# Reordered start-up and first group (coefficient, projection and value stages), and the last two groups' normalisation moved from the Vector engine to the Scalar engine

A Trainium2 kernel in raw Bass, reviewed for correctness before it was run.

## The reference

~~~python
import numpy as np
import jax
import jax.numpy as jnp
def _softmax(x, axis=-1):
    return jax.nn.softmax(x, axis=axis)
def _gelu(x):
    return jax.nn.gelu(x, approximate=True)
def _silu(x):
    return jax.nn.silu(x)
def _sigmoid(x):
    return jax.nn.sigmoid(x)
def _layernorm(x, axis=-1, eps=1e-05):
    m = jnp.mean(x, axis=axis, keepdims=True)
    v = jnp.var(x, axis=axis, keepdims=True)
    return (x - m) / jnp.sqrt(v + eps)
def _scatter_add(tgt, idx, src, axis=0):
    return tgt.at[idx].add(src)
def _segment_sum(src, seg, n):
    return jax.ops.segment_sum(src, seg, n)
kernel_name = 'mk_adj_resnorm_d1_adj_r2_e5d22d'
def setup_inputs(seed: int=0):
    np.random.seed(seed)
    _w = jnp.asarray
    def _rec_inputs():
        import jax
        import jax.numpy as jnp
        _gk = jax.random.key(seed)
        x = 0.0002141 + 1 * jax.random.normal(jax.random.fold_in(_gk, 1), (128, 64, 384), jnp.float32)
        _a = jax.random.bernoulli(jax.random.fold_in(_gk, 2), 0.125, (128, 64, 64))
        _a = jnp.logical_or(_a, jnp.swapaxes(_a, -1, -2))
        _a = jnp.logical_or(_a, jnp.eye(64, dtype=bool))
        adj = _a.astype(jnp.int32)
        return (x, adj)
    x, adj = _rec_inputs()
    def _L0_gnn_setup():
        import jax, jax.numpy as jnp
        import numpy as np
        B, S, HID, DEP, DS, NTYPES = (8, 128, 384, 64, 384, 45)
        NEG = -1000000000.0
        key = jax.random.key(seed)
        ks = jax.random.split(key, 10)
        sc = lambda fan_in: 1.0 / np.sqrt(fan_in)
        return {'h': jax.random.normal(ks[0], (B, S, HID), dtype=jnp.float32), 'dep_type_matrix': jax.random.randint(ks[1], (B, S, S), 0, NTYPES), 'dep_emb_table': jax.random.normal(ks[2], (NTYPES, DEP), dtype=jnp.float32), 'W1_w': jax.random.normal(ks[3], (HID + DEP, DS), dtype=jnp.float32) * sc(HID + DEP), 'W1_b': jnp.zeros((DS,), dtype=jnp.float32), 'W2_w': jax.random.normal(ks[4], (HID + DEP, DS), dtype=jnp.float32) * sc(HID + DEP), 'W2_b': jnp.zeros((DS,), dtype=jnp.float32), 'gcn_w': jax.random.normal(ks[5], (HID, HID), dtype=jnp.float32) * sc(HID), 'gcn_b': jnp.zeros((HID,), dtype=jnp.float32), 'Wo_w': jax.random.normal(ks[6], (DS, HID), dtype=jnp.float32) * sc(DS), 'Wo_b': jnp.zeros((HID,), dtype=jnp.float32)}
    _L0_gnn_all = _L0_gnn_setup()
    _L0_gnn_in = {k: v for k, v in _L0_gnn_all.items() if k in ('dep_emb_table', 'W1_w', 'W1_b', 'W2_w', 'W2_b', 'gcn_w', 'gcn_b', 'Wo_w', 'Wo_b')}
    del _L0_gnn_all
    return {'x': x, 'adj': adj, 'L0_gnn_dep_emb_table': _L0_gnn_in['dep_emb_table'], 'L0_gnn_W1_w': _L0_gnn_in['W1_w'], 'L0_gnn_W1_b': _L0_gnn_in['W1_b'], 'L0_gnn_W2_w': _L0_gnn_in['W2_w'], 'L0_gnn_W2_b': _L0_gnn_in['W2_b'], 'L0_gnn_gcn_w': _L0_gnn_in['gcn_w'], 'L0_gnn_gcn_b': _L0_gnn_in['gcn_b'], 'L0_gnn_Wo_w': _L0_gnn_in['Wo_w'], 'L0_gnn_Wo_b': _L0_gnn_in['Wo_b']}
def reference(x, adj, L0_gnn_dep_emb_table, L0_gnn_W1_w, L0_gnn_W1_b, L0_gnn_W2_w, L0_gnn_W2_b, L0_gnn_gcn_w, L0_gnn_gcn_b, L0_gnn_Wo_w, L0_gnn_Wo_b):
    import jax
    import jax.numpy as jnp
    def _L0_gnn_ref(h, dep_type_matrix, dep_emb_table, W1_w, W1_b, W2_w, W2_b, gcn_w, gcn_b, Wo_w, Wo_b):
        import jax, jax.numpy as jnp
        import numpy as np
        B, S, HID, DEP, DS, NTYPES = (8, 128, 384, 64, 384, 45)
        NEG = -1000000000.0
        adj = dep_type_matrix != 0
        dep_emb = dep_emb_table[dep_type_matrix]
        hi_t = jnp.einsum('bid,de->bie', h, W1_w[:HID])[:, :, None, :] + jnp.einsum('bijd,de->bije', dep_emb, W1_w[HID:]) + W1_b
        hj_t = jnp.einsum('bjd,de->bje', h, W2_w[:HID])[:, None, :, :] + jnp.einsum('bijd,de->bije', dep_emb, W2_w[HID:]) + W2_b
        relevance = jnp.sum(hi_t * hj_t, axis=-1)
        masked = jnp.where(adj, relevance, NEG)
        A = jax.nn.softmax(masked, axis=2)
        h_syn = h
        for _ in range(1):
            aggregated = jnp.einsum('bij,bjd->bid', A, h_syn)
            h_syn = jax.nn.relu(aggregated @ gcn_w + gcn_b)
        return h_syn @ Wo_w + Wo_b
    x = _layernorm(x + _L0_gnn_ref(x, adj, L0_gnn_dep_emb_table, L0_gnn_W1_w, L0_gnn_W1_b, L0_gnn_W2_w, L0_gnn_W2_b, L0_gnn_gcn_w, L0_gnn_gcn_b, L0_gnn_Wo_w, L0_gnn_Wo_b), axis=-1)
    return x
_drawn_inputs = setup_inputs
def setup_inputs(seed=0):
    import zlib
    import numpy as np
    out = dict(_drawn_inputs(seed))
    spreads = {'L0_gnn_W1_b': (0.0, 0.1),
     'L0_gnn_W2_b': (0.0, 0.1),
     'L0_gnn_gcn_b': (0.0, 0.1),
     'L0_gnn_Wo_b': (0.0, 0.1)}
    factors = {}
    for name, (base, spread) in spreads.items():
        noise = np.random.default_rng([zlib.crc32(name.encode()), seed]).standard_normal(out[name].shape)
        drawn = base * np.exp(spread * noise) if base else spread * noise
        out[name] = jnp.asarray(drawn.astype(out[name].dtype))
    for name, factor in factors.items():
        out[name] = (out[name] * factor).astype(out[name].dtype)
    return out
~~~

## The kernel before

This version passed the check below.

Parts that the change does not touch are left out, as marked.

~~~python
from contextlib import ExitStack
import concourse.bass as bass
from concourse import mybir
F32 = mybir.dt.float32
F32R = mybir.dt.float32r
I32 = mybir.dt.int32
ALU = mybir.AluOpType
ACT = mybir.ActivationFunctionType
AX_X = mybir.AxisListType.X
AX_XY = mybir.AxisListType.XY
P = 128
NEG = 1.0e9
EPS = 1e-5
WARM_UP = 2
def gnn_layernorm_kernel(nc, x, x_t, adj, adj_t, edge, biases, w1_t, w2_t, gcn_w, wo_w, wo_b, out):
    HID, TOKENS = x_t.shape
    NODES = adj.shape[2]
    EDIM, NTYPES = edge.shape[0], edge.shape[1] - 2 * HID
    C = HID // P
    PAIRS = 4
    GT = PAIRS * P
    GROUPS = TOKENS // GT
    HALVES = PAIRS // 2
    HW = HID + 2
# ... lines 25 to 34 left out
    with ExitStack() as ctx:
        def sb(name, shape, dt=F32):
            return ctx.enter_context(nc.sbuf_tensor(name, shape, dt))
        def sem(name):
            return ctx.enter_context(nc.semaphore(name))
# ... lines 40 to 78 left out
        hs_lo = sb("hs_lo", [P, C, GT], F32R)
        y_sb = sb("y_sb", [P, 2, PAIRS, HID])
        stats = sb("stats", [P, PAIRS, 6])
        mv = sb("mv", [P, PAIRS, 2])
        veps = sb("veps", [P, PAIRS])
        mhalf = sb("mhalf", [P, PAIRS])
        eps_sb = sb("eps_sb", [P, PAIRS])
        rstd = sb("rstd", [P, PAIRS])
        adj_max = sb("adj_max", [P, PAIRS, NODES], I32)
        row_max = sb("row_max", [P, 1])
        all_max = sb("all_max", [1, 1])
        general = sb("general", [1, 1], I32)
        kinds = sb("kinds", [P, NTYPES], I32)
        ones = sb("ones", [P, 1])
        c1_all = sb("c1_all", [P, C, NTYPES])
# ... lines 94 to 104 left out
        bank = [ctx.enter_context(nc.psum_tensor(f"bank{i}", [P, 512], F32)) for i in range(8)]
        PROJ_BANK = bank[0:3]
        VALUE_BANK = [bank[0], bank[1], bank[3], bank[2]]
        OUT_BANK = bank[3:7]
        MIX_BANK = bank[4:7]
        score = bank[7]
        M_BANK = bank[4:7]
        C_BANK = bank[2], bank[7]
# ... lines 113 to 168 left out
        added = sem("added")
        statd = sem("statd")
        aggrd = sem("aggrd")
        veps_ready = sem("veps_ready")
        rstd_ready = sem("rstd_ready")
        y_ready = sem("y_ready")
        kinds_ready = sem("kinds_ready")
        zero_ready = sem("zero_ready")
        c_all_mm = sem("c_all_mm")
        c_all_ready = sem("c_all_ready")
        c12_ready = sem("c12_ready")
        tables_mm = sem("tables_mm")
        tables_ready = sem("tables_ready")
# ... lines 182 to 208 left out
        def run(eng, body):
# ... lines 210 to 213 left out
            body(GROUPS - 1, 1, False, True)
        def half(g, slot):
            return g // 2 if isinstance(g, int) else (g - slot) // 2
        STORES = [HALVES * (GROUPS // 2), HALVES * (GROUPS // 2 - 1) + PAIRS]
        block = ctx.enter_context(nc.Block())
        @block.sync
        def _(sp):
            for slot in range(2):
                sp.sem_inc(stored[slot], 1)
            sp.dma_start(edge_sb[:], edge).then_inc(edge_loaded, 16)
            for c in range(C):
                sp.dma_start(w2t_sb[:, c, 0:HID], w2_t[c * P:(c + 1) * P]).then_inc(w12_loaded[c], 16)
# ... lines 226 to 234 left out
            sp.dma_start(x_sb[:, 0], x_rows[0]).then_inc(x_loaded[0], 16)
            def store(g, slot, h):
                qs = slice(2 * h, 2 * h + 2)
                sp.wait_ge(y_ready, HALVES * g + h + 1)
                sp.dma_start(out_rows[g][:, qs], y_sb[:, slot, qs]).then_inc(stored[slot], 16)
            sp.dma_start(x_sb[:, 1], x_rows[1]).then_inc(x_loaded[1], 16)
            with sp.Fori(0, (GROUPS - 2) // 2) as i:
                for par in (1, 0):
# ... lines 243 to 248 left out
                    sp.dma_start(adj_sb[:, 1 - par], adj_rows[g + 1]).then_inc(adj_loaded[1 - par], 16)
                    sp.wait_ge(added, PAIRS * g)
                    sp.dma_start(x_sb[:, 1 - par], x_rows[g + 1]).then_inc(x_loaded[1 - par], 16)
                    for h in range(HALVES):
                        store(g - 1, 1 - par, h)
            for h in range(HALVES):
                store(GROUPS - 2, 0, h)
            for q in range(PAIRS):
                sp.wait_ge(y_ready, HALVES * (GROUPS - 1) + q + 1)
                sp.dma_start(out_rows[GROUPS - 1][:, q], y_sb[:, 1, q]).then_inc(stored[1], 16)
            again = is_general(sp)
            for slot in range(2):
                sp.wait_ge(stored[slot], 1 + 16 * STORES[slot])
            with sp.If(again):
                sp.sem_inc(pair_stored, 1)
                with sp.Fori(0, TOKENS // P) as n:
# ... lines 265 to 269 left out
                    sp.wait_ge(pair_y_ready, n + 1)
                    sp.dma_start(out_pair[n], y_sb[:, 0, 0, :]).then_inc(pair_stored, 16)
                sp.wait_ge(pair_stored, 1 + 16 * (TOKENS // P))
        @block.tensor
        def _(pe):
            def three(acc, a_hi, a_lo, b_hi, b_lo, first, last):
                pe.matmul(acc, a_hi, b_hi, start=first, stop=False)
                pe.matmul(acc, a_hi, b_lo, start=False, stop=False)
                return pe.matmul(acc, a_lo, b_hi, start=False, stop=last)
            def proj(g, par, all_values=False):
                pe.wait_ge(xlo, g + 1)
                for f in range(C):
                    pe.wait_ge(hg_ready, PAIRS * (g + 1) if all_values and f == 2 else PAIRS * g + min(f + 1, 2))
                    fs = slice(f * P, (f + 1) * P)
                    for c in range(C):
                        mm = three(PROJ_BANK[f][:, 0:GT], m_hi[:, c, fs], m_lo[:, c, fs],
                                   xt_hi[:, par, c, :], xt_lo[:, par, c, :], c == 0, c == C - 1)
                    mm.then_inc(proj_mm, 1)
            def score_stage(g, par):
                pe.wait_ge(gt_ready, C * (g + 1))
                if not (isinstance(g, int) and g == 0):
                    pe.wait_ge(at_ready, g)
                for q in range(PAIRS):
                    for c in range(C):
                        for h in range(2):
                            ts = slice(q * P + h * NODES, q * P + (h + 1) * NODES)
                            mm = pe.matmul(score[h * NODES:(h + 1) * NODES, ts], gt_sb[:, c, ts],
                                           xt_sb[:, par, c, ts], start=(c == 0), stop=(c == C - 1))
                mm.then_inc(score_mm, 1)
            def value(g, par, q):
                if isinstance(g, int) and g == 0 and q < 2:
                    pe.wait_ge(xt0_lo, 1)
                else:
                    pe.wait_ge(xlo, g + 1)
                if q < 2:
                    if not isinstance(g, int) or g > 0:
                        pe.wait_ge(gt_ready, C * (g - 1) + q + 1)
                elif q == 2 and isinstance(g, int) and g == 1:
                    pe.wait_ge(hg_ready, 3)
                elif q == 3:
                    pe.wait_ge(gt_ready, C if isinstance(g, int) and g == 1 else C * (g + 1))
                ts = slice(q * P, (q + 1) * P)
                for c in range(C):
                    mm = three(VALUE_BANK[q][:, 0:HW], xt_hi[:, par, c, ts], xt_lo[:, par, c, ts],
                               gcn_hi[:, c, :], gcn_lo[:, c, :], c == 0, c == C - 1)
                mm.then_inc(value_mm, 1)
            def turn(g):
                pe.wait_ge(normed, 2 * (g + 1))
                for q in range(PAIRS):
                    mm = pe.transpose(score[:, q * P:(q + 1) * P], attn[:, q, :], ident[:])
                mm.then_inc(turn_mm, 1)
            def mix(g, par):
                pe.wait_ge(at_ready, g + 1)
                pe.wait_ge(hg_ready, PAIRS * (g + 1))
                for f in range(C):
                    if not (isinstance(g, int) and g == 0):
                        pe.wait_ge(added, PAIRS * (g - 1) + f + 2)
                    for q in range(PAIRS):
                        ts = slice(q * P, (q + 1) * P)
                        mm = pe.matmul(MIX_BANK[f][:, ts], hg_sb[:, par, q, f * P:(f + 1) * P], at_sb[:, ts],
                                       start=True, stop=True)
                    mm.then_inc(mix_mm, 1)
            def out_chunk(g, q, c):
                if c == 0:
                    if q > 0:
                        pe.wait_ge(hsr, C * g + q)
                    elif not (isinstance(g, int) and g == GROUPS - 1):
                        pe.wait_ge(hg_ready, PAIRS * (g + 1) + 3)
                ts = slice(q * P, (q + 1) * P)
                acc = OUT_BANK[q][:, 0:HID]
# ... lines 340 to 344 left out
                else:
                    pe.wait_ge(hslo, 2 * g + (1 if c == 0 else 2))
                mm = pe.matmul(acc, hs_lo[:, c, ts], wo_hi[:, c, :], start=False, stop=(c == C - 1))
                if c == C - 1:
                    mm.then_inc(out_mm, 1)
            pe.wait_ge(attn_zero, 1)
            for _ in range(WARM_UP):
                pe.matmul(OUT_BANK[0][:, 0:HID], attn[:, 0, :], attn[:, 0:C, :].rearrange("p q n -> p (q n)"),
                          start=True, stop=True)
            pe.wait_ge(edge_loaded, 16)
            for acc, w, done in ((C_BANK[1], w2e_sb, c2_mm), (C_BANK[0], w1e_sb, c1_mm)):
                for c in range(C):
                    mm = pe.matmul(acc[:, c:c + 1], w[:, c * P:(c + 1) * P], emb_sb[:, 1:2],
                                   start=True, stop=True)
                mm.then_inc(done, 1)
            pe.wait_ge(c2_ready, 1)
            for c in range(C):
                pe.wait_ge(w12_loaded[c], 32)
                for d in range(C):
                    mm = pe.matmul(M_BANK[d][:, 0:HID + 1], w1t_sb[:, c, d * P:(d + 1) * P], w2t_sb[:, c, :],
                                   start=(c == 0), stop=(c == C - 1))
                    if c == C - 1:
                        mm.then_inc(m_mm, 1)
            pe.wait_ge(c1_ready, 1)
            for d in range(C):
                for c in range(C):
                    pe.matmul(score[:, d:d + 1], w2t_sb[:, c, d * P:(d + 1) * P], c1_sb[:, c:c + 1],
                              start=(c == 0), stop=(c == C - 1))
            for c in range(C):
                mm = pe.matmul(score[:, C:C + 1], c1_sb[:, c:c + 1].to_broadcast([P, P]),
                               w2t_sb[:, c, HID:HID + 1], start=(c == 0), stop=(c == C - 1))
            mm.then_inc(rk_mm, 1)
            pe.wait_ge(gcn_lo_ready, 1 + C)
            for q in range(2):
                value(0, 0, q)
            pe.wait_ge(m_lo_ready, C)
            proj(0, 0)
            value(0, 0, 2)
            value(0, 0, 3)
            def body(g, par, first, last):
                score_stage(g, par)
                if first:
                    for q in range(3):
                        value(1, 1, q)
                    pe.wait_ge(ident_ready, 1)
                    pe.wait_ge(wo_lo_ready, 1)
                else:
                    for q in range(PAIRS):
                        for c in range(C):
                            out_chunk(g - 1, q, c)
                    if not last:
                        value(g + 1, 1 - par, 0)
                turn(g)
                if first:
                    value(1, 1, 3)
                elif not last:
                    value(g + 1, 1 - par, 1)
                mix(g, par)
                if not last:
                    proj(g + 1, 1 - par, all_values=first)
                if not first and not last:
                    value(g + 1, 1 - par, 2)
                    value(g + 1, 1 - par, 3)
            run(pe, body)
            for c in range(C):
                for q in range(2):
                    out_chunk(GROUPS - 1, q, c)
            for q in range(2, PAIRS):
                for c in range(C):
                    out_chunk(GROUPS - 1, q, c)
            pe.wait_ge(rowmax_ready, 1)
            pe.wait_ge(at_ready, GROUPS)
            pe.transpose(score[0:1, 0:P], row_max[:], ident[:]).then_inc(rowmax_mm, 1)
            with pe.If(is_general(pe)):
                for slot in range(2):
                    pe.wait_ge(stored[slot], 1 + 16 * STORES[slot])
                for n, w in enumerate((w1e_sb, w2e_sb)):
                    for c in range(C):
                        mm = pe.matmul(bank[n][:, c * NTYPES:(c + 1) * NTYPES], w[:, c * P:(c + 1) * P], emb_sb,
                                       start=True, stop=True)
                mm.then_inc(c_all_mm, 1)
                pe.wait_ge(c_all_ready, 1)
                pe.wait_ge(c12_ready, 1)
# ... lines 428 to 432 left out
                for c in range(C):
                    mm = pe.matmul(bank[4][:, 0:NTYPES], ones[:].to_broadcast([P, P]), c12_all[:, c, :],
                                   start=(c == 0), stop=(c == C - 1))
                mm.then_inc(tables_mm, 1)
                pe.wait_ge(tables_ready, 1)
                with pe.Fori(0, TOKENS // P) as n:
# ... lines 439 to 445 left out
                    for acc, table in ((bank[1][:, 0:HID], gcn_sb), (bank[2][:, 0:NTYPES], u_all),
                                       (bank[3][:, 0:NTYPES], r_all)):
                        for c in range(C):
                            mm = pe.matmul(acc, xt_sb[:, 0, c, 0:P], table[:, c, :], start=(c == 0), stop=(c == C - 1))
                    mm.then_inc(pair_x_mm, 1)
                    pe.wait_ge(pair_x_ready, n + 1)
                    for c in range(C):
                        pe.matmul(score[:, 0:P], gt_sb[:, c, 0:P], xt_sb[:, 0, c, 0:P], start=(c == 0), stop=False)
                    pe.wait_ge(pair_pick, 6 * n + 3)
                    pe.matmul(score[:, 0:P], pick_r[:], ident[:], start=False, stop=True).then_inc(pair_score_mm, 1)
                    pe.wait_ge(pair_attn, n + 1)
                    pe.transpose(score[:, P:2 * P], attn[:, 0, :], ident[:]).then_inc(pair_turn_mm, 1)
                    pe.wait_ge(pair_at_ready, n + 1)
                    for f in range(C):
                        mm = pe.matmul(bank[4][:, f * P:(f + 1) * P], hg_sb[:, 0, 0, f * P:(f + 1) * P],
                                       at_sb[:, 0:P], start=True, stop=True)
                    mm.then_inc(pair_mix_mm, 1)
                    pe.wait_ge(pair_hs_ready, n + 1)
                    for c in range(C):
                        mm = pe.matmul(bank[5][:, 0:HID], hs_sb[:, c, 0:P], wo_sb[:, c, :],
                                       start=(c == 0), stop=(c == C - 1))
                    mm.then_inc(pair_out_mm, 1)
        @block.scalar
        def _(act):
            act.dma_start(bias_sb[:], biases).then_inc(bias_loaded, 16)
            def split_x(g, slot):
                act.wait_ge(xt_loaded[slot], 16 * (half(g, slot) + 1))
                act.copy(xt_hi[:, slot], xt_sb[:, slot]).then_inc(xhi, 1)
            def project_out(g):
                for f in range(C):
                    act.wait_ge(proj_mm, C * g + f + 1)
                    act.activation(gt_sb[:, f, :], PROJ_BANK[f][:, 0:GT], ACT.Identity,
                                   bias=r_sb[:, f:f + 1]).then_inc(gt_ready, 1)
            act.wait_ge(xt0_loaded, 16)
            act.copy(xt_hi[:, 0, :, 0:GT // 2], xt_sb[:, 0, :, 0:GT // 2]).then_inc(xt0_hi, 1)
            act.wait_ge(gcn_loaded, 16)
            act.copy(gcn_hi[:, :, 0:HID], gcn_sb[:]).then_inc(gcn_hi_ready, 1)
            act.wait_ge(xt_loaded[0], 16)
            act.copy(xt_hi[:, 0, :, GT // 2:GT], xt_sb[:, 0, :, GT // 2:GT]).then_inc(xhi, 1)
            for d in range(C):
                act.wait_ge(m_mm, d + 1)
                act.copy(gcn_hi[:, d, HID:HW], M_BANK[d][:, HID:HID + 1].to_broadcast([P, 2])).then_inc(gcn_hi_ready, 1)
            for d in range(C):
                act.wait_ge(gcn_lo_ready, d + 2)
                act.copy(m_hi[:, d, :], M_BANK[d][:, 0:HID]).then_inc(m_hi_ready, 1)
            split_x(1, 1)
            act.wait_ge(wo_loaded, 16)
            act.copy(wo_hi[:], wo_sb[:]).then_inc(wo_hi_ready, 1)
            act.wait_ge(rk_ready, 1)
            act.wait_ge(bias_loaded, 16)
            project_out(0)
            def body(g, par, first, last):
                if not first and not last:
                    split_x(g + 1, 1 - par)
                act.wait_ge(masked, 3 * (g + 1))
                for q in range(PAIRS):
                    a = act.activation(prob[:, q, :], rel[:, q, :], ACT.Exp, bias=nmax[:, q:q + 1],
                                       accum_out=psum_row[:, q:q + 1])
                a.then_inc(expd, 1)
                act.wait_ge(turn_mm, g + 1)
                act.copy(at_sb[:], score[:, 0:GT]).then_inc(at_ready, 1)
                for f in range(C):
                    act.wait_ge(mix_mm, C * g + f + 1)
                    act.activation(hs_sb[:, f, :], MIX_BANK[f][:, 0:GT], ACT.Relu,
                                   bias=gb_sb[:, f:f + 1]).then_inc(hsr, 1)
                if not last:
                    project_out(g + 1)
            run(act, body)
            with act.If(is_general(act)):
                with act.Fori(0, TOKENS // P) as n:
                    act.wait_ge(pair_rel, 5 * (n + 1))
                    act.activation(prob[:, 0, :], rel[:, 0, :], ACT.Exp, bias=nmax[:, 0:1],
                                   accum_out=psum_row[:, 0:1]).then_inc(pair_exp, 1)
                    act.wait_ge(pair_turn_mm, n + 1)
                    act.copy(at_sb[:, 0:P], score[:, P:2 * P]).then_inc(pair_at_ready, 1)
# ... lines 521 to 526 left out
        def _(dve):
            def value_out(g, slot, q):
                dve.wait_ge(value_mm, PAIRS * g + q + 1)
                dve.tensor_copy(hg_sb[:, slot, q, :], VALUE_BANK[q][:, 0:HID + 1]).then_inc(hg_ready, 1)
            def residual(g, slot, q):
                if q == 0:
                    dve.wait_ge(xb, g + 1)
                    dve.wait_ge(stored[slot], 1 + 16 * HALVES * half(g, slot))
                dve.wait_ge(out_mm, PAIRS * g + q + 1)
                dve.tensor_tensor(y_sb[:, slot, q, :], OUT_BANK[q][:, 0:HID], x_sb[:, slot, q, :],
                                  ALU.add).then_inc(added, 1)
                dve.wait_ge(added, PAIRS * g + q + 1)
                dve.bn_stats(stats[:, q, :], y_sb[:, slot, q, :]).then_inc(statd, 1)
            def moments(pairs):
                for q in pairs:
                    a = dve.bn_aggr(mv[:, q, :], stats[:, q, :])
                a.then_inc(aggrd, 1)
            def normalise(g, slot, n, pairs):
                dve.wait_ge(rstd_ready, HALVES * g + n)
                for q in pairs:
                    a = dve.tensor_scalar(y_sb[:, slot, q, :], y_sb[:, slot, q, :], mv[:, q, 0:1], rstd[:, q:q + 1],
                                          ALU.subtract, ALU.mult)
                a.then_inc(y_ready, 1)
            dve.memset(attn[:], 0.0).then_inc(attn_zero, 1)
            dve.memset(adj_max[:], 0).then_inc(max_zero, 1)
            dve.wait_ge(bias_loaded, 16)
            dve.wait_ge(c2_mm, 1)
            dve.tensor_tensor(w2t_sb[:, :, HID], C_BANK[1][:, 0:C], b2_sb, ALU.add).then_inc(c2_ready, 1)
            dve.wait_ge(c1_mm, 1)
            dve.tensor_tensor(c1_sb[:], C_BANK[0][:, 0:C], b1_sb, ALU.add).then_inc(c1_ready, 1)
            halves = [slice(0, GT // 2), slice(GT // 2, GT)]
            dve.wait_ge(xt0_hi, 1)
            dve.tensor_tensor(xt_lo[:, 0, :, halves[0]], xt_sb[:, 0, :, halves[0]], f32(xt_hi[:, 0, :, halves[0]]),
                              ALU.subtract).then_inc(xt0_lo, 1)
            dve.wait_ge(gcn_hi_ready, 1)
            dve.tensor_tensor(gcn_lo[:, :, 0:HID], gcn_sb[:], f32(gcn_hi[:, :, 0:HID]),
                              ALU.subtract).then_inc(gcn_lo_ready, 1)
            for d in range(C):
                dve.wait_ge(gcn_hi_ready, d + 2)
                dve.tensor_tensor(gcn_lo[:, d, HID:HW], M_BANK[d][:, HID:HID + 1].to_broadcast([P, 2]),
                                  f32(gcn_hi[:, d, HID:HW]), ALU.subtract).then_inc(gcn_lo_ready, 1)
            dve.wait_ge(xhi, 1)
            dve.tensor_tensor(xt_lo[:, 0, :, halves[1]], xt_sb[:, 0, :, halves[1]], f32(xt_hi[:, 0, :, halves[1]]),
                              ALU.subtract).then_inc(xlo, 1)
            for d in range(C):
                dve.wait_ge(m_hi_ready, d + 1)
                dve.tensor_tensor(m_lo[:, d, :], M_BANK[d][:, 0:HID], f32(m_hi[:, d, :]),
                                  ALU.subtract).then_inc(m_lo_ready, 1)
            dve.wait_ge(rk_mm, 1)
            dve.tensor_copy(k_sb[:], score[:, C:C + 1])
            dve.tensor_copy(r_sb[:], score[:, 0:C]).then_inc(rk_ready, 1)
            for q in range(2):
                value_out(0, 0, q)
            dve.wait_ge(wo_hi_ready, 1)
            dve.tensor_tensor(wo_lo[:], wo_sb[:], f32(wo_hi[:]), ALU.subtract).then_inc(wo_lo_ready, 1)
            for q in range(2, PAIRS):
                value_out(0, 0, q)
            def body(g, par, first, last):
                dve.wait_ge(hg_ready, PAIRS * (g + 1))
                dve.tensor_scalar(srow[:], hg_sb[:, par, :, HID], k_sb[:, 0:1], None, ALU.add).then_inc(srow_ready, 1)
                dve.wait_ge(score_mm, g + 1)
                dve.wait_ge(negm, g + 1)
# ... lines 589 to 598 left out
                dve.wait_ge(masked, 3 * g + 1)
                dve.tensor_tensor(rel[:], rel[:], neg_sb[:, par], ALU.add).then_inc(masked, 1)
                dve.wait_ge(masked, 3 * g + 2)
                dve.tensor_reduce(nmax[:], rel[:], AX_X, ALU.max, negate=True).then_inc(masked, 1)
# ... lines 603 to 619 left out
                a.then_inc(normed, 1)
                if not first:
                    residual(g - 1, 1 - par, 1)
                    dve.wait_ge(statd, PAIRS * (g - 1) + 2)
                    residual(g - 1, 1 - par, 2)
                    moments((0, 1))
                    residual(g - 1, 1 - par, 3)
                    dve.wait_ge(statd, PAIRS * g)
                if first:
                    for q in range(PAIRS):
                        value_out(1, 1, q)
                elif not last:
                    value_out(g + 1, 1 - par, 0)
                    moments((2, 3))
                    normalise(g - 1, 1 - par, 1, (0, 1))
                    value_out(g + 1, 1 - par, 1)
                    normalise(g - 1, 1 - par, 2, (2, 3))
                else:
                    moments((2, 3))
                for f in range(C):
                    dve.wait_ge(hsr, C * g + f + 1)
                    dve.tensor_copy(hs_hi[:, f, :], hs_sb[:, f, :]).then_inc(hshi, 1)
                    if (f != 1) if last else (f == 1):
                        dve.wait_ge(hshi, C * g + f + 1)
                        dve.tensor_tensor(hs_lo[:, f, :], hs_sb[:, f, :], f32(hs_hi[:, f, :]),
                                          ALU.subtract).then_inc(hslo if last else hslo1, 1)
                if not first and not last:
                    value_out(g + 1, 1 - par, 2)
                    value_out(g + 1, 1 - par, 3)
                if last:
                    normalise(g - 1, 1 - par, 1, (0, 1))
                    normalise(g - 1, 1 - par, 2, (2, 3))
                    dve.wait_ge(adjmax, GROUPS)
                    dve.tensor_reduce(row_max[:], adj_max[:], AX_XY, ALU.max).then_inc(rowmax_ready, 1)
            run(dve, body)
            g = GROUPS - 1
            for q in range(PAIRS):
                residual(g, 1, q)
                dve.wait_ge(statd, PAIRS * g + q + 1)
                moments((q,))
                if q > 0:
                    normalise(g, 1, q, (q - 1,))
            normalise(g, 1, PAIRS, (PAIRS - 1,))
            dve.wait_ge(rowmax_mm, 1)
            dve.tensor_reduce(all_max[:], score[0:1, 0:P], AX_X, ALU.max).then_inc(allmax_ready, 1)
            dve.wait_ge(allmax_ready, 1)
            dve.tensor_scalar(general[:], all_max[:], 1.0, None, ALU.is_gt).then_inc(general_ready, 1)
            with dve.If(is_general(dve)):
                dve.memset(ones[:], 1.0)
                dve.memset(pick_r[:], 0.0).then_inc(zero_ready, 1)
                dve.wait_ge(c_all_mm, 1)
                for n, (c_all, b_sb) in enumerate(((c1_all, b1_sb), (c2_all, b2_sb))):
                    for c in range(C):
                        a = dve.tensor_scalar(c_all[:, c, :], bank[n][:, c * NTYPES:(c + 1) * NTYPES],
                                              b_sb[:, c:c + 1], None, ALU.add)
                a.then_inc(c_all_ready, 1)
                dve.wait_ge(c_all_ready, 1)
                dve.tensor_tensor(c12_all[:], c1_all[:], c2_all[:], ALU.mult).then_inc(c12_ready, 1)
                dve.wait_ge(tables_mm, 1)
                for c in range(C):
# ... lines 680 to 687 left out
                with dve.Fori(0, TOKENS // P) as n:
# ... lines 689 to 692 left out
                    dve.tensor_copy(xr_sb[:], bank[3][:, 0:NTYPES])
                    dve.tensor_tensor(xu_sb[:], bank[2][:, 0:NTYPES], k_all[:], ALU.add).then_inc(pair_x_ready, 1)
                    dve.wait_ge(pair_adj_loaded, 32 * (n + 1))
                    for side, row in ((1, xr_sb), (0, xu_sb)):
                        done = 6 * n + (0 if side else 3)
                        if not side:
                            dve.wait_ge(pair_pick, done)
                        dve.tensor_tensor(onehot[:], adj_sb[:, side, 0, :].rearrange("p (m o) -> p m o", o=1)
                                          .to_broadcast([P, NODES, NTYPES]), spread(kinds[:]),
                                          ALU.is_equal).then_inc(pair_pick, 1)
                        dve.wait_ge(pair_x_ready, n + 1)
                        dve.wait_ge(pair_pick, done + 1)
                        dve.tensor_tensor(onehot[:], onehot[:], spread(row[:]), ALU.mult).then_inc(pair_pick, 1)
                        dve.wait_ge(pair_pick, done + 2)
                        if side:
                            for h in range(2):
# ... lines 709 to 721 left out
                    dve.tensor_scalar(neg_sb[:, 0, 0, :], edges[:], NEG, -NEG, ALU.mult, ALU.add)
                    dve.tensor_tensor(rel[:, 0, :], rel[:, 0, :], edges[:], ALU.mult).then_inc(pair_rel, 1)
                    dve.wait_ge(pair_rel, 5 * n + 3)
                    dve.tensor_tensor(rel[:, 0, :], rel[:, 0, :], neg_sb[:, 0, 0, :], ALU.add).then_inc(pair_rel, 1)
                    dve.wait_ge(pair_rel, 5 * n + 4)
                    dve.tensor_reduce(nmax[:, 0:1], rel[:, 0, :], AX_X, ALU.max, negate=True).then_inc(pair_rel, 1)
# ... lines 728 to 737 left out
                    dve.tensor_tensor(y_sb[:, 0, 0, :], bank[5][:, 0:HID], x_sb[:, 0, 0, :],
                                      ALU.add).then_inc(pair_y, 1)
                    dve.wait_ge(pair_y, 3 * n + 1)
                    dve.tensor_tensor(y_sb[:, 0, 0, :], y_sb[:, 0, 0, :], wob_sb[:], ALU.add).then_inc(pair_y, 1)
                    dve.wait_ge(pair_y, 3 * n + 2)
                    dve.bn_stats(stats[:, 0, :], y_sb[:, 0, 0, :]).then_inc(pair_y, 1)
                    dve.wait_ge(pair_y, 3 * (n + 1))
                    dve.tensor_copy(stats[:, 1, :], stats[:, 0, :])
                    dve.bn_aggr(mv[:, 0, :], stats[:, 0, :]).then_inc(pair_aggr, 1)
                    dve.wait_ge(pair_rstd, n + 1)
                    dve.tensor_scalar(y_sb[:, 0, 0, :], y_sb[:, 0, 0, :], mv[:, 0, 0:1], rstd[:, 0:1],
                                      ALU.subtract, ALU.mult).then_inc(pair_y_ready, 1)
        @block.gpsimd
        def _(pool):
            def split_x(g, slot):
                pool.wait_ge(xhi, g + 1)
                pool.wait_ge(adj_loaded[slot], 16 * (half(g, slot) + 1))
                if not isinstance(g, int) or g > 1:
                    pool.wait_ge(masked, 3 * (g - 1))
                pool.tensor_tensor(xt_lo[:, slot], xt_sb[:, slot], f32(xt_hi[:, slot]),
                                   ALU.subtract).then_inc(xlo, 1)
            def mask(g, slot):
                pool.tensor_scalar(neg_sb[:, slot], adj_sb[:, slot], NEG, -NEG, ALU.mult, ALU.add).then_inc(negm, 1)
            def bias_x(g, slot):
                pool.wait_ge(x_loaded[slot], 16 * (half(g, slot) + 1))
                pool.tensor_tensor(x_sb[:, slot], x_sb[:, slot],
                                   wob_sb[:].rearrange("p (o n) -> p o n", o=1).to_broadcast([P, PAIRS, HID]),
                                   ALU.add).then_inc(xb, 1)
            def inverse_std(g, part, qs):
                n = HALVES * g + part + 1
                pool.wait_ge(aggrd, n)
                pool.tensor_tensor(veps[:, qs], mv[:, qs, 1], eps_sb[:, qs], ALU.add).then_inc(veps_ready, 1)
                pool.wait_ge(veps_ready, n)
                pool.tensor_tensor(rstd[:, qs], veps[:, qs], mhalf[:, qs], ALU.pow).then_inc(rstd_ready, 1)
            pool.memset(mhalf[:], -0.5)
            pool.memset(eps_sb[:], EPS)
            pool.iota(kinds[:], pattern=[[1, NTYPES]], base=0, channel_multiplier=0).then_inc(kinds_ready, 1)
            pool.memset(ident[:], 0.0).then_inc(ident_zero, 1)
            pool.wait_ge(ident_zero, 1)
            pool.affine_select(out=ident[:], in_=ident[:], compare_op=ALU.not_equal, fill=1.0, base=0,
                               pattern=[[-1, P]], channel_multiplier=1).then_inc(ident_ready, 1)
            pool.wait_ge(adj_loaded[0], 16)
            mask(0, 0)
            pool.wait_ge(xlo, 1)
            split_x(1, 1)
            mask(1, 1)
            pool.wait_ge(wob_loaded, 16)
            bias_x(0, 0)
            def body(g, par, first, last):
                if not first and not last:
                    split_x(g + 1, 1 - par)
                    mask(g + 1, 1 - par)
                if not first:
                    inverse_std(g - 1, 0, slice(0, 2))
                    inverse_std(g - 1, 1, slice(2, 4))
                if not last:
                    bias_x(g + 1, 1 - par)
                for f in ((1,) if last else (0, 2)):
                    pool.wait_ge(hshi, C * g + f + 1)
                    pool.tensor_tensor(hs_lo[:, f, :], hs_sb[:, f, :], f32(hs_hi[:, f, :]),
                                       ALU.subtract).then_inc(hslo1 if last else hslo, 1)
            run(pool, body)
            for q in range(PAIRS):
                inverse_std(GROUPS - 1, q, slice(q, q + 1))
            with pool.If(is_general(pool)):
                with pool.Fori(0, TOKENS // P) as n:
                    pool.wait_ge(pair_aggr, n + 1)
                    pool.tensor_tensor(veps[:, 0:1], mv[:, 0, 1:2], eps_sb[:, 0:1], ALU.add).then_inc(pair_veps, 1)
                    pool.wait_ge(pair_veps, n + 1)
                    pool.tensor_tensor(rstd[:, 0:1], veps[:, 0:1], mhalf[:, 0:1], ALU.pow).then_inc(pair_rstd, 1)
def kernel(x, adj, L0_gnn_dep_emb_table, L0_gnn_W1_w, L0_gnn_W1_b, L0_gnn_W2_w, L0_gnn_W2_b,
           L0_gnn_gcn_w, L0_gnn_gcn_b, L0_gnn_Wo_w, L0_gnn_Wo_b):
# ... lines 810 to 832 left out
    for name, a in laid_out.items():
        a = np.ascontiguousarray(a)
        arrays[f"in_{name}_dram"] = a
        args.append(nc.dram_tensor(f"in_{name}_dram", a.shape, mybir.dt.from_np(a.dtype), kind="ExternalInput").ap())
    out = nc.dram_tensor("out_0_dram", x.shape, F32, kind="ExternalOutput").ap()
# ... lines 838 to 841 left out
~~~

## The change

The change shortens both ends of the pipeline. At the start, the W1 coefficient stage moves behind the M matmuls, the first value products interleave with the score constants, and group 1's projection runs during group 0's softmax. At the end, the Scalar engine normalises group 14 and three of group 15's four pairs as `rstd*y + nmr`, with `nmr = -mean*rstd` computed on GpSimd. New semaphores `nmr_ready` and `y_end` carry the hand-offs, and the Vector engine keeps only the last pair.

~~~diff
--- before.py
+++ after.py
@@ -10,9 +10,9 @@
 AX_XY = mybir.AxisListType.XY
 P = 128
 NEG = 1.0e9
 EPS = 1e-5
-WARM_UP = 2
+WARM_UP = 3
 def gnn_layernorm_kernel(nc, x, x_t, adj, adj_t, edge, biases, w1_t, w2_t, gcn_w, wo_w, wo_b, out):
     HID, TOKENS = x_t.shape
     NODES = adj.shape[2]
     EDIM, NTYPES = edge.shape[0], edge.shape[1] - 2 * HID
@@ -83,8 +83,9 @@
         veps = sb("veps", [P, PAIRS])
         mhalf = sb("mhalf", [P, PAIRS])
         eps_sb = sb("eps_sb", [P, PAIRS])
         rstd = sb("rstd", [P, PAIRS])
+        nmr = sb("nmr", [P, PAIRS])
         adj_max = sb("adj_max", [P, PAIRS, NODES], I32)
         row_max = sb("row_max", [P, 1])
         all_max = sb("all_max", [1, 1])
         general = sb("general", [1, 1], I32)
@@ -171,8 +172,10 @@
         aggrd = sem("aggrd")
         veps_ready = sem("veps_ready")
         rstd_ready = sem("rstd_ready")
         y_ready = sem("y_ready")
+        nmr_ready = sem("nmr_ready")
+        y_end = sem("y_end")
         kinds_ready = sem("kinds_ready")
         zero_ready = sem("zero_ready")
         c_all_mm = sem("c_all_mm")
         c_all_ready = sem("c_all_ready")
@@ -251,11 +254,15 @@
                     sp.dma_start(x_sb[:, 1 - par], x_rows[g + 1]).then_inc(x_loaded[1 - par], 16)
                     for h in range(HALVES):
                         store(g - 1, 1 - par, h)
             for h in range(HALVES):
-                store(GROUPS - 2, 0, h)
+                sp.wait_ge(y_end, h + 1)
+                sp.dma_start(out_rows[GROUPS - 2][:, 2 * h:2 * h + 2], y_sb[:, 0, 2 * h:2 * h + 2]).then_inc(stored[0], 16)
             for q in range(PAIRS):
-                sp.wait_ge(y_ready, HALVES * (GROUPS - 1) + q + 1)
+                if q < PAIRS - 1:
+                    sp.wait_ge(y_end, HALVES + q + 1)
+                else:
+                    sp.wait_ge(y_ready, HALVES * (GROUPS - 2) + 1)
                 sp.dma_start(out_rows[GROUPS - 1][:, q], y_sb[:, 1, q]).then_inc(stored[1], 16)
             again = is_general(sp)
             for slot in range(2):
                 sp.wait_ge(stored[slot], 1 + 16 * STORES[slot])
@@ -275,12 +282,12 @@
             def three(acc, a_hi, a_lo, b_hi, b_lo, first, last):
                 pe.matmul(acc, a_hi, b_hi, start=first, stop=False)
                 pe.matmul(acc, a_hi, b_lo, start=False, stop=False)
                 return pe.matmul(acc, a_lo, b_hi, start=False, stop=last)
-            def proj(g, par, all_values=False):
+            def proj(g, par):
                 pe.wait_ge(xlo, g + 1)
                 for f in range(C):
-                    pe.wait_ge(hg_ready, PAIRS * (g + 1) if all_values and f == 2 else PAIRS * g + min(f + 1, 2))
+                    pe.wait_ge(hg_ready, PAIRS if isinstance(g, int) and g == 1 else PAIRS * g + min(f + 1, 2))
                     fs = slice(f * P, (f + 1) * P)
                     for c in range(C):
                         mm = three(PROJ_BANK[f][:, 0:GT], m_hi[:, c, fs], m_lo[:, c, fs],
                                    xt_hi[:, par, c, :], xt_lo[:, par, c, :], c == 0, c == C - 1)
@@ -301,14 +308,16 @@
                     pe.wait_ge(xt0_lo, 1)
                 else:
                     pe.wait_ge(xlo, g + 1)
                 if q < 2:
-                    if not isinstance(g, int) or g > 0:
+                    if isinstance(g, int) and g == 1:
+                        pe.wait_ge(gt_ready, C + q + 1)
+                    elif not isinstance(g, int) or g > 0:
                         pe.wait_ge(gt_ready, C * (g - 1) + q + 1)
                 elif q == 2 and isinstance(g, int) and g == 1:
                     pe.wait_ge(hg_ready, 3)
                 elif q == 3:
-                    pe.wait_ge(gt_ready, C if isinstance(g, int) and g == 1 else C * (g + 1))
+                    pe.wait_ge(gt_ready, C * (g + 1))
                 ts = slice(q * P, (q + 1) * P)
                 for c in range(C):
                     mm = three(VALUE_BANK[q][:, 0:HW], xt_hi[:, par, c, ts], xt_lo[:, par, c, ts],
                                gcn_hi[:, c, :], gcn_lo[:, c, :], c == 0, c == C - 1)
@@ -350,43 +359,44 @@
             pe.wait_ge(attn_zero, 1)
             for _ in range(WARM_UP):
                 pe.matmul(OUT_BANK[0][:, 0:HID], attn[:, 0, :], attn[:, 0:C, :].rearrange("p q n -> p (q n)"),
                           start=True, stop=True)
-            pe.wait_ge(edge_loaded, 16)
-            for acc, w, done in ((C_BANK[1], w2e_sb, c2_mm), (C_BANK[0], w1e_sb, c1_mm)):
+            def c_stage(n, w, done):
                 for c in range(C):
-                    mm = pe.matmul(acc[:, c:c + 1], w[:, c * P:(c + 1) * P], emb_sb[:, 1:2],
+                    mm = pe.matmul(C_BANK[n][:, c:c + 1], w[:, c * P:(c + 1) * P], emb_sb[:, 1:2],
                                    start=True, stop=True)
                 mm.then_inc(done, 1)
+            pe.wait_ge(edge_loaded, 16)
+            c_stage(1, w2e_sb, c2_mm)
             pe.wait_ge(c2_ready, 1)
             for c in range(C):
                 pe.wait_ge(w12_loaded[c], 32)
                 for d in range(C):
                     mm = pe.matmul(M_BANK[d][:, 0:HID + 1], w1t_sb[:, c, d * P:(d + 1) * P], w2t_sb[:, c, :],
                                    start=(c == 0), stop=(c == C - 1))
                     if c == C - 1:
                         mm.then_inc(m_mm, 1)
+            c_stage(0, w1e_sb, c1_mm)
+            pe.wait_ge(gcn_lo_ready, 1 + C)
+            value(0, 0, 0)
             pe.wait_ge(c1_ready, 1)
             for d in range(C):
                 for c in range(C):
                     pe.matmul(score[:, d:d + 1], w2t_sb[:, c, d * P:(d + 1) * P], c1_sb[:, c:c + 1],
                               start=(c == 0), stop=(c == C - 1))
+            value(0, 0, 1)
             for c in range(C):
                 mm = pe.matmul(score[:, C:C + 1], c1_sb[:, c:c + 1].to_broadcast([P, P]),
                                w2t_sb[:, c, HID:HID + 1], start=(c == 0), stop=(c == C - 1))
             mm.then_inc(rk_mm, 1)
-            pe.wait_ge(gcn_lo_ready, 1 + C)
-            for q in range(2):
-                value(0, 0, q)
             pe.wait_ge(m_lo_ready, C)
             proj(0, 0)
             value(0, 0, 2)
             value(0, 0, 3)
             def body(g, par, first, last):
                 score_stage(g, par)
                 if first:
-                    for q in range(3):
-                        value(1, 1, q)
+                    proj(1, 1)
                     pe.wait_ge(ident_ready, 1)
                     pe.wait_ge(wo_lo_ready, 1)
                 else:
                     for q in range(PAIRS):
@@ -395,15 +405,17 @@
                     if not last:
                         value(g + 1, 1 - par, 0)
                 turn(g)
                 if first:
-                    value(1, 1, 3)
+                    value(1, 1, 0)
                 elif not last:
                     value(g + 1, 1 - par, 1)
                 mix(g, par)
+                if first:
+                    value(1, 1, 1)
+                elif not last:
+                    proj(g + 1, 1 - par)
                 if not last:
-                    proj(g + 1, 1 - par, all_values=first)
-                if not first and not last:
                     value(g + 1, 1 - par, 2)
                     value(g + 1, 1 - par, 3)
             run(pe, body)
             for c in range(C):
@@ -470,13 +482,19 @@
             act.dma_start(bias_sb[:], biases).then_inc(bias_loaded, 16)
             def split_x(g, slot):
                 act.wait_ge(xt_loaded[slot], 16 * (half(g, slot) + 1))
                 act.copy(xt_hi[:, slot], xt_sb[:, slot]).then_inc(xhi, 1)
-            def project_out(g):
-                for f in range(C):
+            def project_out(g, chunks=range(C)):
+                for f in chunks:
                     act.wait_ge(proj_mm, C * g + f + 1)
                     act.activation(gt_sb[:, f, :], PROJ_BANK[f][:, 0:GT], ACT.Identity,
                                    bias=r_sb[:, f:f + 1]).then_inc(gt_ready, 1)
+            def normalise(g, slot, part, pairs):
+                act.wait_ge(nmr_ready, part + 1)
+                for q in pairs:
+                    a = act.activation(y_sb[:, slot, q, :], y_sb[:, slot, q, :], ACT.Identity,
+                                       bias=nmr[:, q:q + 1], scale=rstd[:, q:q + 1])
+                a.then_inc(y_end, 1)
             act.wait_ge(xt0_loaded, 16)
             act.copy(xt_hi[:, 0, :, 0:GT // 2], xt_sb[:, 0, :, 0:GT // 2]).then_inc(xt0_hi, 1)
             act.wait_ge(gcn_loaded, 16)
             act.copy(gcn_hi[:, :, 0:HID], gcn_sb[:]).then_inc(gcn_hi_ready, 1)
@@ -496,22 +514,31 @@
             project_out(0)
             def body(g, par, first, last):
                 if not first and not last:
                     split_x(g + 1, 1 - par)
+                if first:
+                    project_out(1, (0,))
                 act.wait_ge(masked, 3 * (g + 1))
                 for q in range(PAIRS):
                     a = act.activation(prob[:, q, :], rel[:, q, :], ACT.Exp, bias=nmax[:, q:q + 1],
                                        accum_out=psum_row[:, q:q + 1])
                 a.then_inc(expd, 1)
+                if first:
+                    project_out(1, (1, 2))
                 act.wait_ge(turn_mm, g + 1)
                 act.copy(at_sb[:], score[:, 0:GT]).then_inc(at_ready, 1)
                 for f in range(C):
                     act.wait_ge(mix_mm, C * g + f + 1)
                     act.activation(hs_sb[:, f, :], MIX_BANK[f][:, 0:GT], ACT.Relu,
                                    bias=gb_sb[:, f:f + 1]).then_inc(hsr, 1)
-                if not last:
+                if last:
+                    normalise(g - 1, 0, 0, (0, 1))
+                    normalise(g - 1, 0, 1, (2, 3))
+                elif not first:
                     project_out(g + 1)
             run(act, body)
+            for q in range(PAIRS - 1):
+                normalise(GROUPS - 1, 1, HALVES + q, (q,))
             with act.If(is_general(act)):
                 with act.Fori(0, TOKENS // P) as n:
                     act.wait_ge(pair_rel, 5 * (n + 1))
                     act.activation(prob[:, 0, :], rel[:, 0, :], ACT.Exp, bias=nmax[:, 0:1],
@@ -551,10 +578,8 @@
             dve.memset(adj_max[:], 0).then_inc(max_zero, 1)
             dve.wait_ge(bias_loaded, 16)
             dve.wait_ge(c2_mm, 1)
             dve.tensor_tensor(w2t_sb[:, :, HID], C_BANK[1][:, 0:C], b2_sb, ALU.add).then_inc(c2_ready, 1)
-            dve.wait_ge(c1_mm, 1)
-            dve.tensor_tensor(c1_sb[:], C_BANK[0][:, 0:C], b1_sb, ALU.add).then_inc(c1_ready, 1)
             halves = [slice(0, GT // 2), slice(GT // 2, GT)]
             dve.wait_ge(xt0_hi, 1)
             dve.tensor_tensor(xt_lo[:, 0, :, halves[0]], xt_sb[:, 0, :, halves[0]], f32(xt_hi[:, 0, :, halves[0]]),
                               ALU.subtract).then_inc(xt0_lo, 1)
@@ -564,20 +589,22 @@
             for d in range(C):
                 dve.wait_ge(gcn_hi_ready, d + 2)
                 dve.tensor_tensor(gcn_lo[:, d, HID:HW], M_BANK[d][:, HID:HID + 1].to_broadcast([P, 2]),
                                   f32(gcn_hi[:, d, HID:HW]), ALU.subtract).then_inc(gcn_lo_ready, 1)
+            dve.wait_ge(c1_mm, 1)
+            dve.tensor_tensor(c1_sb[:], C_BANK[0][:, 0:C], b1_sb, ALU.add).then_inc(c1_ready, 1)
             dve.wait_ge(xhi, 1)
             dve.tensor_tensor(xt_lo[:, 0, :, halves[1]], xt_sb[:, 0, :, halves[1]], f32(xt_hi[:, 0, :, halves[1]]),
                               ALU.subtract).then_inc(xlo, 1)
             for d in range(C):
                 dve.wait_ge(m_hi_ready, d + 1)
                 dve.tensor_tensor(m_lo[:, d, :], M_BANK[d][:, 0:HID], f32(m_hi[:, d, :]),
                                   ALU.subtract).then_inc(m_lo_ready, 1)
+            value_out(0, 0, 0)
             dve.wait_ge(rk_mm, 1)
             dve.tensor_copy(k_sb[:], score[:, C:C + 1])
             dve.tensor_copy(r_sb[:], score[:, 0:C]).then_inc(rk_ready, 1)
-            for q in range(2):
-                value_out(0, 0, q)
+            value_out(0, 0, 1)
             dve.wait_ge(wo_hi_ready, 1)
             dve.tensor_tensor(wo_lo[:], wo_sb[:], f32(wo_hi[:]), ALU.subtract).then_inc(wo_lo_ready, 1)
             for q in range(2, PAIRS):
                 value_out(0, 0, q)
@@ -625,10 +652,9 @@
                     moments((0, 1))
                     residual(g - 1, 1 - par, 3)
                     dve.wait_ge(statd, PAIRS * g)
                 if first:
-                    for q in range(PAIRS):
-                        value_out(1, 1, q)
+                    value_out(1, 1, 0)
                 elif not last:
                     value_out(g + 1, 1 - par, 0)
                     moments((2, 3))
                     normalise(g - 1, 1 - par, 1, (0, 1))
@@ -642,29 +668,27 @@
                     if (f != 1) if last else (f == 1):
                         dve.wait_ge(hshi, C * g + f + 1)
                         dve.tensor_tensor(hs_lo[:, f, :], hs_sb[:, f, :], f32(hs_hi[:, f, :]),
                                           ALU.subtract).then_inc(hslo if last else hslo1, 1)
-                if not first and not last:
+                if first:
+                    value_out(1, 1, 1)
+                if not last:
                     value_out(g + 1, 1 - par, 2)
                     value_out(g + 1, 1 - par, 3)
                 if last:
-                    normalise(g - 1, 1 - par, 1, (0, 1))
-                    normalise(g - 1, 1 - par, 2, (2, 3))
                     dve.wait_ge(adjmax, GROUPS)
                     dve.tensor_reduce(row_max[:], adj_max[:], AX_XY, ALU.max).then_inc(rowmax_ready, 1)
             run(dve, body)
             g = GROUPS - 1
             for q in range(PAIRS):
                 residual(g, 1, q)
                 dve.wait_ge(statd, PAIRS * g + q + 1)
                 moments((q,))
-                if q > 0:
-                    normalise(g, 1, q, (q - 1,))
-            normalise(g, 1, PAIRS, (PAIRS - 1,))
             dve.wait_ge(rowmax_mm, 1)
             dve.tensor_reduce(all_max[:], score[0:1, 0:P], AX_X, ALU.max).then_inc(allmax_ready, 1)
             dve.wait_ge(allmax_ready, 1)
             dve.tensor_scalar(general[:], all_max[:], 1.0, None, ALU.is_gt).then_inc(general_ready, 1)
+            normalise(g, 1, PAIRS, (PAIRS - 1,))
             with dve.If(is_general(dve)):
                 dve.memset(ones[:], 1.0)
                 dve.memset(pick_r[:], 0.0).then_inc(zero_ready, 1)
                 dve.wait_ge(c_all_mm, 1)
@@ -768,8 +792,13 @@
                 pool.wait_ge(aggrd, n)
                 pool.tensor_tensor(veps[:, qs], mv[:, qs, 1], eps_sb[:, qs], ALU.add).then_inc(veps_ready, 1)
                 pool.wait_ge(veps_ready, n)
                 pool.tensor_tensor(rstd[:, qs], veps[:, qs], mhalf[:, qs], ALU.pow).then_inc(rstd_ready, 1)
+            def shift(g, part, pairs):
+                pool.wait_ge(rstd_ready, HALVES * g + part + 1)
+                for q in pairs:
+                    a = pool.tensor_scalar(nmr[:, q:q + 1], mv[:, q, 0:1], rstd[:, q:q + 1], -1.0, ALU.mult, ALU.mult)
+                a.then_inc(nmr_ready, 1)
             pool.memset(mhalf[:], -0.5)
             pool.memset(eps_sb[:], EPS)
             pool.iota(kinds[:], pattern=[[1, NTYPES]], base=0, channel_multiplier=0).then_inc(kinds_ready, 1)
             pool.memset(ident[:], 0.0).then_inc(ident_zero, 1)
@@ -787,10 +816,12 @@
                 if not first and not last:
                     split_x(g + 1, 1 - par)
                     mask(g + 1, 1 - par)
                 if not first:
-                    inverse_std(g - 1, 0, slice(0, 2))
-                    inverse_std(g - 1, 1, slice(2, 4))
+                    for h in range(HALVES):
+                        inverse_std(g - 1, h, slice(2 * h, 2 * h + 2))
+                        if last:
+                            shift(g - 1, h, (2 * h, 2 * h + 1))
                 if not last:
                     bias_x(g + 1, 1 - par)
                 for f in ((1,) if last else (0, 2)):
                     pool.wait_ge(hshi, C * g + f + 1)
@@ -798,8 +829,10 @@
                                        ALU.subtract).then_inc(hslo1 if last else hslo, 1)
             run(pool, body)
             for q in range(PAIRS):
                 inverse_std(GROUPS - 1, q, slice(q, q + 1))
+                if q < PAIRS - 1:
+                    shift(GROUPS - 1, q, (q,))
             with pool.If(is_general(pool)):
                 with pool.Fori(0, TOKENS // P) as n:
                     pool.wait_ge(pair_aggr, n + 1)
                     pool.tensor_tensor(veps[:, 0:1], mv[:, 0, 1:2], eps_sb[:, 0:1], ALU.add).then_inc(pair_veps, 1)
~~~

## The check

The check is the build for the chip, then a run in the instruction-level simulator with its race detector on. The run must end, and the outputs must be finite and agree with the reference within bounds. The ways it can end:

A. it passes
B. a data race: two accesses to the same memory (SBUF, PSUM or DRAM) that nothing orders, a PSUM bank conflict among them
C. a semaphore race: a wait that different increments can meet, or an increment or clear that is not ordered with a wait and can change what the wait sees
D. deadlock or hang: instructions wait on each other for ever, whether the build finds the cycle, the simulator stops, or the run times out
E. NaN or inf turns up in an output or on the way
F. wrong values: finite, but they differ from the reference by more than the check allows
G. a read of memory that was never written or still holds another tile's data, or an access out of bounds
H. the build refuses the kernel: no space, an operand or instruction that the hardware rules do not allow, or a check of the builder such as low-precision accumulation
I. the chip stops the program with an error

## The review, before the run

Sizes: TOKENS 8192, GT 512, GROUPS 16, C 3, PAIRS 4, HALVES 2. Group 0 is peeled, 1..14 loop, 15 is peeled.

**Start-up: safe.**
- `value(0,0,0)` needs `gcn_lo_ready` 4 and `xt0_lo`. The Vector engine posts both before its moved `wait_ge(c1_mm, 1)`, so there is no cycle.
- Bank 2 (`C_BANK[0]`) is read for `c1_sb` before `c1_ready`. PE waits on that long before `proj(0,0)` writes bank 2.
- Bank 7's c2 read is ordered by `c2_ready`.
- `proj(0,0)` waits on `hg_ready` 1, 2, 2, and `value_out` 0 and 1 post exactly those.

**First group: safe.**
- `proj(1,1)` waits on `hg_ready` 4, so all value reads of banks 0 to 2 are done. `score_stage(0)` already waited on `gt_ready` 3.
- ACT rewrites `gt_sb[:,0]` only after `proj_mm` 4, which PE posts after the group 0 score matmuls.
- `value(1,1,0)`, `value(1,1,1)` and `value(1,1,3)` wait on `gt_ready` 4, 5 and 6, which match the split `project_out(1, ...)`. `value(1,1,2)` waits on `hg_ready` 3 for bank 3.
- `out_chunk(0,0,0)` comes first on PE and waits on `hg_ready` 7, which covers both reads.
- `proj(2)` f=2 waits on `hg_ready` 10, past the 8 that bank 2 needs.

**Tail counts: safe.**
- `y_ready` reaches 28 in the loop and 29 with the last pair. Sync waits on `HALVES*(GROUPS-2)+1` = 29.
- `nmr_ready` goes 1, 2 for group 14 and 3, 4, 5 for group 15. ACT waits on 1 to 5.
- `y_end` goes 1 to 5 and Sync waits on 1 to 5.
- `aggrd` and `rstd_ready` both reach 34, as before.

**Tail data.**
- `y_sb`: the ACT write follows `bn_stats` through `statd`, `aggrd`, `rstd_ready` and `nmr_ready`. The stores follow `y_end`.
- `mv`: group 15's `moments((0,))` overwrites what GpSimd's `shift(14, ...)` reads. GpSimd posts `hslo1` 16 after those shifts, PE consumes it before `out_mm` 61, and the Vector residual waits on `out_mm` 61. This is ordered.
- `rstd` and `nmr` have one slot per pair, `rstd` shared by every group and `nmr` by groups 14 and 15. ACT reads `rstd[:, q:q+1]` and `nmr[:, q:q+1]` for group 14 in `normalise(g - 1, 0, 0, (0, 1))`, placed after the group 15 Relu loop. GpSimd then rewrites `rstd[:,0]` in `inverse_std(15, 0, slice(0, 1))` and `nmr[:,0]` in `shift(15, 0, (0,))`.

What would hold that GpSimd write back? It waits on `aggrd` 31, which comes from the Vector moments of group 15 pair 0. Those wait on `out_mm` 61, `xb` 16 and `stored[1]` 225. The out matmuls depend on ACT only through `hsr`, at most 48, and ACT posts that before it starts normalising group 14.

`stored[1]` 225 covers odd groups up to 13. Only Sync waits on `y_end`, and its group 14 stores raise `stored[0]`, which neither the Vector residual of group 15 nor GpSimd consults. No chain leads from ACT's reads to GpSimd's writes. The same holds for pairs 1 and 2, and for `rstd[:,3]`.

In the old version the Vector engine normalised group 14 before posting `aggrd` 31, so the rewrite was ordered. That edge left with the move. Timing probably puts ACT's reads first, so the values may come out right, but an ordering-based detector should report it. A GpSimd wait on `y_end` before group 15's `inverse_std` would close it.

**Numerics and legality.** `rstd*y - mean*rstd` in fp32 is fine. Per-partition bias and scale pointers are legal on ScalarE, as the Trainium skill's "ScalarE: Activation LUTs" states. `nmr` adds 16 bytes per partition.

Least trust: the single-buffered `rstd`/`nmr` between ACT's group 14 normalise and GpSimd's group 15 `inverse_std` and `shift`.

A 0.19, B 0.73, C 0.02, D 0.02, E 0.005, F 0.015, G 0.01, H 0.01, I 0.00

Forecast: B.

## The result

The version failed with a data race.

~~~text
RaceCondition: Single-core race (core 0)
WRITE(rstd) without proper synchronization with prior op READ(rstd) which is Activation instruction #203, but this WRITE is only synchronized with Activation instructions through #202.
Prior Instruction I-1361 : ACT Activation wait:S[nmr_ready]>=1 out=[dt.float32@y_sb_set:[[3072, 128], [1, 384]]] in=[dt.float32@y_sb_set:[[3072, 128], [1, 384]], dt.float32@nmr_set:[[4, 128], [1, 1]], dt.float32@rstd_set:[[4, 128], [1, 1]], 0] func=ActivationFunctionType.Identity 
Current Instruction I-2072 :  PL TensorTensor wait:S[veps_ready]>=31 out=[dt.float32@rstd_set:[[4, 128], [1, 1]]] in=[dt.float32@veps_set:[[4, 128], [1, 1]], dt.float32@mhalf_set:[[4, 128], [1, 1]]] op=AluOpType.pow  update:S[rstd_ready]++1
~~~

## The repair

A later version passed the same check. Against the failing version:

~~~diff
--- before.py
+++ after.py
@@ -822,18 +822,19 @@
                         if last:
                             shift(g - 1, h, (2 * h, 2 * h + 1))
                 if not last:
                     bias_x(g + 1, 1 - par)
                 for f in ((1,) if last else (0, 2)):
                     pool.wait_ge(hshi, C * g + f + 1)
                     pool.tensor_tensor(hs_lo[:, f, :], hs_sb[:, f, :], f32(hs_hi[:, f, :]),
                                        ALU.subtract).then_inc(hslo1 if last else hslo, 1)
             run(pool, body)
+            pool.wait_ge(y_end, HALVES)
             for q in range(PAIRS):
                 inverse_std(GROUPS - 1, q, slice(q, q + 1))
                 if q < PAIRS - 1:
                     shift(GROUPS - 1, q, (q,))
             with pool.If(is_general(pool)):
                 with pool.Fori(0, TOKENS // P) as n:
                     pool.wait_ge(pair_aggr, n + 1)
                     pool.tensor_tensor(veps[:, 0:1], mv[:, 0, 1:2], eps_sb[:, 0:1], ALU.add).then_inc(pair_veps, 1)
                     pool.wait_ge(pair_veps, n + 1)
~~~

## Why

**The fault.** `rstd` and `nmr` are `sb("rstd", [P, PAIRS])` and `sb("nmr", [P, PAIRS])`: one slot per pair, `rstd` reused by every group and `nmr` by groups 14 and 15. The change made the Scalar engine a reader of both for group 14, through `normalise(g - 1, 0, 0, (0, 1))` and `normalise(g - 1, 0, 1, (2, 3))`. GpSimd then rewrites the slots for group 15 with `inverse_std(GROUPS - 1, q, slice(q, q + 1))` and `shift(GROUPS - 1, q, (q,))`. Nothing makes it wait for the Scalar reads.

**The message, matched to the code.**
- The prior instruction is an Identity activation that waits for `nmr_ready` >= 1. `normalise` waits on `part + 1`, so this is part 0. The waiting activation is the first of that call, so it reads pair 0 of group 14.
- The current instruction is the `pow` in `inverse_std`, waiting for `veps_ready` >= 31. With `n = HALVES * g + part + 1`, 31 is 2*15 + 0 + 1: group 15, part 0, writing `rstd[:, 0:1]`.

**Why the order stops one activation short.** Trace back what the write waits for.
1. `aggrd` 31 comes from the Vector engine's `moments((0,))`, which follows `residual(15, 1, 0)`.
2. That residual waits for `out_mm` 61.
3. The last matmul of that output waits on `hslo` 2*15 + 2 = 32.
4. The Vector engine posts `hslo` 32 after `hsr` 48, which is the third Relu of group 15.

In Scalar program order the group 14 normalise comes directly after that Relu. This fits the tool's wording: the write is synchronized through #202 and the read is #203.

After the reads, the Scalar engine posts `y_end`. In the failing version only Sync waits on it. The stores of group 14 then raise `stored[0]`, while the residual of group 15 waits on `stored[1]` >= 225, which covers odd groups up to 13. So no chain leads from the reads to the write.

In the old version the Vector engine normalised group 14 inside its own stream, before the moments that post `aggrd` 31. Its program order supplied the edge. Moving the normalise to another engine removed it.

**The repair.** Its one line is `pool.wait_ge(y_end, HALVES)`, placed before the group 15 `inverse_std` loop.
- The first two increments of `y_end` both come from group 14, one after each pair of activations. A value of 2 means that all four reads are finished.
- The single wait therefore covers the three slots of `nmr` that group 15 rewrites and all four slots of `rstd`, including `rstd[:, 3]`, which the Vector engine later uses for the last pair.
- The wait adds no cycle. The Scalar normalise needs `nmr_ready` 1 and 2, which GpSimd posts earlier, inside `body` for the last group. GpSimd's `hslo1` increment also precedes the new wait.

This is a true ordering of the read before the overwrite, so it cures the fault and does not merely silence the check. The repaired version passed.

**What has nothing to do with it.** The repair leaves alone the start-up reordering, the group 1 projection and value changes, `WARM_UP`, and the new Sync waits on `y_end` and `y_ready`. The pass with those lines unchanged clears them as far as the check goes.

**Not settled.** The tool stopped at `rstd[:, 0]`. That the first three slots of `nmr` and the other slots of `rstd` were exposed in the same way is read from the code, not run. The evidence does not show whether the failing version would have given wrong values, since the run ended at the race.

## On a chip

The chip has no order here either: the Trainium skill's "Trainium Architecture — The Big Picture" says engines run independently and that unsynchronised access to the same memory is a real hazard. If GpSimd wrote first, rows of group 14 would be normalised with group 15's `rstd` or `nmr`, finite but wrong, and nothing in the kernel would report it. By the code GpSimd's write of each slot sits behind that pair's output matmuls and Vector statistics in group 15, so the Scalar engine probably reads first; no chip run is shown.

## The review in hindsight

The review named the cause, the buffers and the letter. The deciding step was to ask "What would hold that GpSimd write back?" and to follow `aggrd` 31 back through `out_mm` 61, `xb` 16 and `stored[1]` 225. It found that the Scalar engine enters that chain only through `hsr`, "at most 48", posted before the group 14 normalise. The tool's #202 against #203 is that same boundary.

It also separated `stored[0]` from `stored[1]`. Without that, the stores of group 14 could have been taken for a protecting edge, since they do wait on `y_end`. The comparison with the old version, where Vector program order supplied the order, explains why the unchanged `inverse_std` became unsafe. The GpSimd wait on `y_end` that it proposed is the repair that passed.

No real flaw shows. It kept 0.19 on a pass and noted that timing might leave the values right, but it said itself that a detector that judges by ordering should report it.

## What to carry to other kernels

When a step moves from one engine to another, list every buffer it reads as well as those it writes, and find the next writer of each, and the next reader of what it writes. An order that came from the old engine's program order can disappear with the move, so check that a chain of semaphore waits leads from the new reader to that next writer when it is on another engine. Check small single-slot statistics as carefully as large tiles, and check that a completion semaphore reaches the engine that overwrites the inputs, not only the engine that stores the result.
